# A change to a kernel

A Trainium2 kernel in raw Bass for eight cores. Each change is traced through the code before it is run; then its result is given, and at the end why.

## The inputs

From the reference program:

~~~python
kernel_name = 'mk_seq_postln_d1_jaxref_1024_d92851'
def setup_inputs(seed: int = 0):
    np.random.seed(seed)
    _w = jnp.asarray
    def _L0_attn_setup():
        import jax, jax.numpy as jnp
        import numpy as np
        import math
        D_MODEL = 1024
        N_HEADS = 16
        D_K = D_MODEL // N_HEADS
        MAX_REL = 32
        key = jax.random.key(seed)
        ks = jax.random.split(key, 8)
        B, S = (8, 1024)
        x = jax.random.normal(ks[0], (B, S, D_MODEL), dtype=jnp.float32)
        scale = 1.0 / math.sqrt(D_MODEL)
        Wq = jax.random.normal(ks[1], (D_MODEL, D_MODEL), dtype=jnp.float32) * scale
        Wk = jax.random.normal(ks[2], (D_MODEL, D_MODEL), dtype=jnp.float32) * scale
        Wv = jax.random.normal(ks[3], (D_MODEL, D_MODEL), dtype=jnp.float32) * scale
        Wo = jax.random.normal(ks[4], (D_MODEL, D_MODEL), dtype=jnp.float32) * scale
        b_o = jnp.zeros((D_MODEL,), dtype=jnp.float32)
        rel_k_emb = jax.random.normal(ks[5], (2 * MAX_REL + 1, D_K), dtype=jnp.float32) * 0.02
        rel_v_emb = jax.random.normal(ks[6], (2 * MAX_REL + 1, D_K), dtype=jnp.float32) * 0.02
        return {'x': x, 'Wq': Wq, 'Wk': Wk, 'Wv': Wv, 'Wo': Wo, 'b_o': b_o, 'rel_k_emb': rel_k_emb, 'rel_v_emb': rel_v_emb}
    _L0_attn_in = _L0_attn_setup()
    def _L0_ffn_setup():
        import jax, jax.numpy as jnp
        import numpy as np
        B, S, D_MODEL, D_HIDDEN = (4, 2048, 1024, 4096)
        def act_quant(x):
            scale = 127.0 / jnp.clip(jnp.max(jnp.abs(x), axis=-1, keepdims=True), 1e-05)
            return jnp.clip(jnp.round(x * scale), -128, 127) / scale
        def weight_quant(w):
            scale = 1.0 / jnp.clip(jnp.mean(jnp.abs(w)), 1e-05)
            return jnp.clip(jnp.round(w * scale), -1, 1) / scale
        def bit_linear(x, w):
            xq = x + jax.lax.stop_gradient(act_quant(x) - x)
            wq = w + jax.lax.stop_gradient(weight_quant(w) - w)
            return jnp.einsum('bsd,hd->bsh', xq, wq)
        def depthwise_conv1d(x_bcl, w, b):
            y = jax.lax.conv_general_dilated(x_bcl, w, window_strides=(1,), padding=[(1, 1)], dimension_numbers=('NCH', 'OIH', 'NCH'), feature_group_count=x_bcl.shape[1])
            return y + b[None, :, None]
        key = jax.random.key(seed)
        ks = jax.random.split(key, 5)
        lim1 = 1.0 / np.sqrt(D_MODEL)
        lim2 = 1.0 / np.sqrt(D_HIDDEN)
        limc = 1.0 / np.sqrt(3.0)
        return {'x': jax.random.normal(ks[0], (B, S, D_MODEL), dtype=jnp.float32), 'w1': jax.random.uniform(ks[1], (D_HIDDEN, D_MODEL), jnp.float32, -lim1, lim1), 'conv_w': jax.random.uniform(ks[2], (D_HIDDEN, 1, 3), jnp.float32, -limc, limc), 'conv_b': jax.random.uniform(ks[3], (D_HIDDEN,), jnp.float32, -limc, limc), 'w2': jax.random.uniform(ks[4], (D_MODEL, D_HIDDEN), jnp.float32, -lim2, lim2)}
    _L0_ffn_in = _L0_ffn_setup()
    _d = {
        "L0_attn_x": _L0_attn_in["x"],
        "L0_attn_Wq": _L0_attn_in["Wq"],
        "L0_attn_Wk": _L0_attn_in["Wk"],
        "L0_attn_Wv": _L0_attn_in["Wv"],
        "L0_attn_Wo": _L0_attn_in["Wo"],
        "L0_attn_b_o": _L0_attn_in["b_o"],
        "L0_attn_rel_k_emb": _L0_attn_in["rel_k_emb"],
        "L0_attn_rel_v_emb": _L0_attn_in["rel_v_emb"],
        "L0_ffn_w1": _L0_ffn_in["w1"],
        "L0_ffn_conv_w": _L0_ffn_in["conv_w"],
        "L0_ffn_conv_b": _L0_ffn_in["conv_b"],
        "L0_ffn_w2": _L0_ffn_in["w2"],
    }
    _x0 = _d["L0_attn_x"]
    _d["L0_attn_x"] = jax.random.normal(jax.random.fold_in(jax.random.key(seed), 1), (8, 2048, 1024), dtype=_x0.dtype)
    del _x0
    return _d
~~~

## The kernel

This version passes the check below. Parts that the changes do not touch are left out, as marked.

~~~python
import numpy as np
import concourse.bass as bass
import concourse.mybir as mybir
from contextlib import ExitStack
from concourse.bass_utils import run_bass_kernel_spmd
F32 = mybir.dt.float32
BF16 = mybir.dt.bfloat16
FP8 = mybir.dt.float8e4
AF = mybir.ActivationFunctionType
ALU = mybir.AluOpType
AX = mybir.AxisListType.X
RND_C = 1.5 * 2 ** 23
LOW = -3.0e38
S, D, H, DH = 2048, 1024, 16, 4096
NT, KC, HC = S // 128, D // 128, DH // 128
NPAIR = 32
LAG = 20
NSTEP = 16 * NPAIR + LAG
NPT = 6
WIN = 192
CW = WIN + 96
CPAD = 8 * CW + 96
LP = 320
USLOT = 4 * 128 * (LP + 1)
FSLOT = 8 * 128 * LP
SB_BYTES = 212832
ABS_AT = 24
WS_AT = 44
class Prog:
    def __init__(self):
        self.nc = bass.Bass("TRN2", target_bir_lowering=False)
        self._dram()
        self._sbuf()
        self._psum()
        self._count()
    def _dram(self):
# ... lines 37 to 42 left out
        self.wo_in = dt("wo_in", [D, D], F32, kind="ExternalInput")
        self.bo_in = dt("bo_in", [1, D], F32, kind="ExternalInput")
        self.rkt_in = dt("rkt_in", [64, 65], F32, kind="ExternalInput")
        self.rv_in = dt("rv_in", [65, 64], F32, kind="ExternalInput")
# ... lines 47 to 52 left out
        self.u_d = dt("u_d", [1, 4 * USLOT], BF16)
        self.w1q_d = dt("w1q_d", [128, KC * DH], FP8)
        self.w2q_d = dt("w2q_d", [128, HC * D], FP8)
        self.x1_d = dt("x1_d", [S, D], F32)
    def _sbuf(self):
        nc = self.nc
        arena = nc.alloc_sbuf_tensor("arena", [128, SB_BYTES], mybir.dt.uint8)
        base = nc.lookup_mloc(arena).addr
        top = [base]
        def at(name, cols, dtype, alias=None, rows=128):
            n = (cols * mybir.dt.size(dtype) + 31) & ~31
            off = top[0] if alias is None else alias
            if alias is None:
                top[0] += n
            return nc.alloc_sbuf_tensor_at(name, [rows, cols], dtype, offset=off)
        o_kt, o_qt, o_vh, o_vl, o_a = (base + 32768 * i for i in range(5))
        o_w = o_a + 65536
        top[0] = o_w
        self.kt = at("kt", 8 * S, BF16, o_kt)
        self.qt = at("qt", 8 * S, BF16, o_qt)
        self.vh = at("vh", NT * D, BF16, o_vh)
        self.vl = at("vl", NT * D, BF16, o_vl)
        self.xt = at("xt", KC * S, BF16, o_a)
        self.wk = at("wk", KC * D, BF16, o_a + 32768)
        self.wv = at("wv", KC * D, BF16, o_a + 32768)
        self.wq = at("wq", KC * D, BF16, o_a + 49152)
        K = 1024
        self.pt = at("pt", NPT * 1024, BF16, o_a)
        self.pw = at("pw", 8 * WIN, BF16, o_a + 12 * K)
        self.ut = at("ut", 2 * 1024, BF16, o_a + 15 * K)
        self.mrow = at("mrow", 2 * 512, BF16, o_a + 19 * K)
        self.mcol = at("mcol", 512, BF16, o_a + 21 * K)
        self.rec = at("rec", 512, F32, o_a + 22 * K)
        self.fbuf = at("fbuf", 2 * 8 * WIN, BF16, o_a + 53 * K)
        self.cb = [at("cb%d" % i, CPAD, BF16, o_a + o * K) for i, o in enumerate((24, 59, 48))]
        self.mx = at("mx", 2 * 48, F32, o_a + 29 * K)
        self.m8 = at("m8", 32, F32, o_a + 29 * K + 384)
        self.onesf = at("onesf", 128, F32, o_a + 29 * K + 512)
        self.xr = [at("xr%d" % i, D, F32, o) for i, o in enumerate(
            (o_w + 4 * K, o_w + 8 * K, o_a, o_a + 4 * K, o_a + 8 * K))]
        self.bob = at("bob", D, F32, o_w)
        self.wo = at("wo", KC * D, BF16, o_a + 32 * K)
        self.qtmp = at("qtmp", 2 * D, F32, o_a + 12 * K)
        self.xq = at("xq", 2 * D, BF16, o_a + 20 * K)
        self.w1q = at("w1q", KC * DH, FP8, o_kt)
        self.xq2 = at("xq2", HC * 512, BF16, o_qt)
        self.xqt = at("xqt", KC * S, BF16, o_vh)
        self.h2 = at("h2", HC * 512, F32, o_a)
        self.w2s = at("w2s", 3 * 4096, FP8, o_vl)
        self.y = at("y", 4 * D, F32, o_vl + 12 * K)
        self.acc2 = at("acc2", 2 * 512, F32, o_vl + 28 * K)
        self.habs = at("habs", 2048, F32, o_w + 4 * K)
        self.s2c = at("s2c", 4 * 128, F32, o_w)
        self.hal = at("hal", HC * 6, F32, o_w + 2048)
        self.cw = at("cw", 3 * HC, F32, o_w + 2816)
        self.cbi = at("cbi", HC, F32, o_w + 3200)
        self.st2 = at("st2", 4 * 12, F32, o_w + 3328)
        self.neg2 = at("neg2", 4, F32, o_w + 3520)
        self.wst = at("wst", 3 * 1024, F32)
        self.w16 = at("w16", 3 * 2048, BF16, o_w)
        self.zrow = at("zrow", 320, BF16, o_qt)
        self.rkt = at("rkt", 65, F32, o_qt + 640)
        self.rvd_st = at("rvd_st", 64, F32, o_qt + 928)
        self.ident = at("ident", 128, BF16)
        self.identf = at("identf", 128, F32)
        self.gk = at("gk", WIN, BF16)
        self.rvd = at("rvd", 128, BF16)
        self.dmix = at("dmix", 64, BF16)
        self.sel = [at("sel%d" % i, 128, BF16) for i in range(3)]
        self.onesb = at("onesb", 64, BF16)
        self.rv64 = at("rv64", 64, F32)
        self.rv0 = at("rv0", 64, F32)
        self.epsc = at("epsc", 1, F32)
        self.n2s = at("n2s", 16, F32)
        self.wsum = at("wsum", 64, F32)
        self.sw = at("sw", 10, F32)
        self.st = at("st", 2 * 22, F32, nc.lookup_mloc(self.gk).addr)
# ... lines 130 to 132 left out
    def _psum(self):
        nc = self.nc
        self.pss = [nc.alloc_psum_tensor("pss%d" % i, [128, 1024], F32) for i in range(3)]
        self.psc = nc.alloc_psum_tensor("psc", [128, 512], F32)
        self.psm = nc.alloc_psum_tensor("psm", [128, 512], F32)
    def bank(self, i):
        if i < 6:
            return self.pss[i // 2][:, (i % 2) * 512:(i % 2) * 512 + 512]
        return self.psc[:, :] if i == 6 else self.psm[:, :]
    def _count(self):
# ... lines 143 to 164 left out
    def rbank(self, j):
        return self.bank(j % 3)
    def ebank(self, j):
        return self.bank(3 + j % 3)
    def window(self, t):
        return (32 if t == 0 else 0), (160 if t == NT - 1 else WIN)
    def kinds(self, g, u):
        r = u - 4 * g
        if r <= -2:
            return ((1, 0, 512),)
        if r >= 3:
            return ((0, 0, 512),)
        c = 128 * (r + 1)
        return tuple(k for k in ((0, 0, c), (2, c, c + 128), (1, c + 128, 512)) if k[1] < k[2])
# ... lines 179 to 221 left out
    def gp_consts(self, e):
        s = self.sem
        e.wait_ge(s["c_set"], 2)
        e.affine_select(self.ident[:, :], self.ident[:, :], [[-1, 128]],
                        ALU.is_equal, 0.0, base=0, channel_multiplier=1)
        e.affine_select(self.identf[:, :], self.identf[:, :], [[-1, 128]],
                        ALU.is_equal, 0.0, base=0, channel_multiplier=1).then_inc(s["c_ident"], 1)
    def gp_load(self, e):
        s = self.sem
        def weight(dst, src, sem):
            for i in range(4):
                e.dma_start(out=dst[:, i * 2048:(i + 1) * 2048],
                            in_=bass.AP(src, i * 256 * D, [[D, 128], [128 * D, 2], [1, D]])
                            ).then_inc(s[sem], 16)
        def columns(nb):
            for i in range(2):
                e.dma_start(out=bass.AP(self.xt, i * 4 * S + nb * 512, [[KC * S, 128], [S, 4], [1, 512]]),
                            in_=bass.AP(self.xt_in, i * 512 * S + nb * 512, [[S, 128], [128 * S, 4], [1, 512]])
                            ).then_inc(s["x_in%d" % nb], 16)
# ... lines 241 to 251 left out
    def pe_proj(self, e):
        s = self.sem
        e.wait_ge(s["wk_in"], 64)
        for i in range(96):
# ... lines 256 to 258 left out
            if i < 64:
# ... lines 260 to 262 left out
                if i == 32:
                    e.wait_ge(s["wq_in"], 64)
                for kc in range(KC):
                    m = e.matmul(o, w[:, kc * D + p * 128: kc * D + p * 128 + 128],
                                 self.xt[:, kc * S + nb * 512: kc * S + nb * 512 + 512],
                                 start=(kc == 0), stop=(kc == KC - 1))
            else:
                tt, hf = (i - 64) // 2, i % 2
                if i == 64:
                    e.wait_ge(s["wv_in"], 64)
                for kc in range(KC):
                    m = e.matmul(o, self.xt[:, kc * S + tt * 128: kc * S + tt * 128 + 128],
                                 self.wv[:, kc * D + hf * 512: kc * D + hf * 512 + 512],
                                 start=(kc == 0), stop=(kc == KC - 1))
            m.then_inc(s["proj_ps"], 1)
    def on_act(self, i):
        return i < ABS_AT and i % 2 == 0
    def proj_free(self, e, i):
        if self.on_act(i):
            e.wait_ge(self.sem["proj_act"], i // 2 + 1)
        else:
            e.wait_ge(self.sem["proj_dve"], sum(1 for k in range(i + 1) if not self.on_act(k)))
    def proj_dst(self, i):
        t, nb, p = (self.kt if i < 32 else self.qt), (i % 32) // 8, i % 8
        return t[:, p * S + nb * 512: p * S + nb * 512 + 512]
    def act_proj(self, e):
        s = self.sem
        for i in range(0, ABS_AT, 2):
            e.wait_ge(s["proj_ps"], i + 1)
            e.activation(self.proj_dst(i), self.bank(i % 8), AF.Copy,
                         scale=1.0 if i < 32 else 0.125).then_inc(s["proj_act"], 1)
        for i in range(64):
            e.wait_ge(s["a_in%d" % (i % 3)], 16 * (i // 3 + 1))
            w = self.wst[:, i % 3 * 1024: i % 3 * 1024 + 1024]
            e.activation(w, w, AF.Abs, accum_out=self.wsum[:, i:i + 1]).then_inc(s["w_abs"], 1)
    def sp_abs(self, e):
        s = self.sem
        e.wait_ge(s["z_out"], 16 * 5)
        e.wait_ge(s["wq_in"], 64)
        for i in range(64):
            if i >= 3:
                e.wait_ge(s["w_abs"], i - 2)
            self.load_w(e, i, s["a_in%d" % (i % 3)])
    def load_w(self, e, i, sem):
        o = self.wst[:, i % 3 * 1024: i % 3 * 1024 + 1024]
        if i < 32:
            kc, c = i // 4, i % 4 * 1024
            e.dma_start(out=o, in_=self.w1_in[kc * 128:(kc + 1) * 128, c:c + 1024]).then_inc(sem, 16)
        else:
            hc = i - 32
            e.dma_start(out=o, in_=self.w2_in[hc * 128:(hc + 1) * 128, :]).then_inc(sem, 16)
    def dve_proj(self, e):
# ... lines 315 to 324 left out
        for i in range(64, 96):
            tt, hf = (i - 64) // 2, i % 2
            e.wait_ge(s["proj_ps"], i + 1)
            c = tt * D + hf * 512
            for dst, rv in ((self.vh, self.rv64), (self.vl, self.rv0)):
                v = e.tensor_add(dst[:, c:c + 512].rearrange("p (h d) -> p h d", d=64),
# ... lines 331 to 333 left out
    def q0(self, pr):
        return (pr % 8) * S + (pr // 8) * 512
    def pe_rel(self, e, pr, i):
        s = self.sem
        j = self.ej["F", pr, i]
        if j >= 3:
            e.wait_ge(s["e_done"], j - 2)
        hs = slice(i // 2 * 64, i // 2 * 64 + 64)
        for k in range(2):
            q = self.q0(pr) + (i % 2 * 2 + k) * 128
            m = e.matmul(self.ebank(j)[:, k * WIN:(k + 1) * WIN], self.qt[hs, q:q + 128], self.gk[hs, :],
                         start=(k == 0), stop=(k == 1))
        m.then_inc(s["e_ps"], 1)
    def band_part(self, T):
        pr, st = divmod(T, 16)
        tl, c = divmod(st, 4)
        t = (pr // 8) * 4 + tl
        w0, w1 = self.window(t)
        return max(128 * t - 32 + w0, 512 * c), min(128 * t - 32 + w1, 512 * c + 512)
    def pe_first(self, e, T):
# ... lines 354 to 358 left out
        for hp in range(2):
# ... lines 360 to 364 left out
            m = e.matmul(self.rbank(j), self.qt[hs, p + t * 128: p + t * 128 + 128],
                         self.kt[hs, p + c * 512: p + c * 512 + 512], start=True, stop=a >= b)
            if a >= b:
                m.then_inc(s["r_ps"], 1)
    def pe_first_band(self, e, T):
# ... lines 370 to 377 left out
        for hp in range(2):
            cb = 96 + (hp * 4 + tl) * CW + a - base
            e.matmul(self.rbank(2 * T + hp)[:, a - 512 * c: b - 512 * c], self.ident[:, :],
                     self.cb[pr % 3][:, cb: cb + b - a], start=False, stop=True).then_inc(s["r_ps"], 1)
    def near(self, pr, u):
        return [tl for tl in range(4) if abs(u - (pr // 8) * 4 - tl) <= 1]
# ... lines 384 to 405 left out
    def pe_second_band(self, e, pr, u):
        s = self.sem
        j = self.ej["S", pr, u]
        near = self.near(pr, u)
        for hp in range(2):
            for tl in near:
                cb = (hp * 4 + tl) * CW + 128 * (u - (pr // 8) * 4 - tl + 1)
                m = e.matmul(self.ebank(j + hp)[:, tl * 128:tl * 128 + 128],
                             self.cb[pr % 3][:, cb:cb + 128], self.ident[:, :], start=False, stop=(tl == near[-1]))
            if near:
                m.then_inc(s["e_ps"], 1)
# ... lines 417 to 443 left out
    def pe_mrow(self, e, pr):
        s = self.sem
        j = self.ej["M", pr, 0]
        e.wait_ge(s["e_done"], j - 2)
        e.wait_ge(s["m"], 8 * (pr + 1))
        for tl in range(4):
            m = e.matmul(self.ebank(j)[:, tl * 128:tl * 128 + 128], self.mcol[:, tl * 128:tl * 128 + 128],
                         self.ident[:, :], start=True, stop=True)
        m.then_inc(s["e_ps"], 1)
# ... lines 453 to 471 left out
    def pe_band(self, e, pr):
        s = self.sem
        for hp in range(2):
            e.wait_ge(s["ut%d" % hp], 32 * (pr + 1))
            for blk in range(2):
                ub = hp * 1024 + blk * 512
                m = e.matmul(self.psc[hp * 64:hp * 64 + 64, :], self.rvd[:, blk * 64:blk * 64 + 64],
                             self.ut[:, ub:ub + 512], start=False, stop=(blk == 1))
        m.then_inc(s["av"], 1)
    def pe_attention(self, e):
# ... lines 482 to 489 left out
        for T in range(NSTEP + 1):
# ... lines 491 to 508 left out
            if T == WS_AT + 2:
# ... lines 510 to 512 left out
                e.matmul(self.ebank(j)[:, 0:2], self.onesf[:, :], self.sw[:, 6:8],
                         start=True, stop=True).then_inc(s["e_ps"], 1)
            if u == 0 and b >= 1:
                self.pe_av(e, b - 1, 15)
# ... lines 517 to 521 left out
    def act_rel(self, e, pr, i):
        s = self.sem
        j = self.ej["F", pr, i]
        e.wait_ge(s["e_ps"], j + 1)
        if pr >= 2 and i == 0:
            e.wait_ge(s["f_out"], 32 * (pr - 1))
        o = ((pr % 2) * 8 + 2 * i) * WIN
        e.activation(self.fbuf[:, o:o + 2 * WIN], self.ebank(j)[:, 0:2 * WIN], AF.Copy).then_inc(s["e_done"], 1)
    def act_exp(self, e, pr, u, hp):
        s = self.sem
        j, n = self.ej["S", pr, u] + hp, 16 * pr + u
        e.wait_ge(s["e_ps"], j + 1)
        if n >= NPT:
            e.wait_ge(s["avs"], n - NPT + 1)
        o = n % NPT * 1024 + hp * 512
        e.activation(self.pt[:, o:o + 512], self.ebank(j), AF.Exp).then_inc(s["e_done"], 1)
    def act_window(self, e, pr, i):
        s = self.sem
        j, hp = self.ej["W", pr, i], i // 2
        e.wait_ge(s["e_ps"], j + 1)
        if i % 2 == 0:
            e.wait_ge(s["u_out%d" % hp], 16 * pr)
        for k in range(2):
            n = 2 * i + k
            w0, w1 = self.window((pr // 8) * 4 + n % 4)
            a = e.activation(self.pw[:, n * WIN + w0:n * WIN + w1], self.ebank(j)[:, k * WIN + w0:k * WIN + w1],
                             AF.Exp, bias=self.m8[:, 24 + n:25 + n])
        a.then_inc(s["e_done"], 1)
    def act_mrow(self, e, pr):
        s = self.sem
        j = self.ej["M", pr, 0]
        e.wait_ge(s["e_ps"], j + 1)
        if pr >= 2:
            e.wait_ge(s["av"], pr - 1)
        o = pr % 2 * 512
        e.activation(self.mrow[:, o:o + 512], self.ebank(j), AF.Copy).then_inc(s["e_done"], 1)
    def act_ln(self, e, pr):
        s = self.sem
        e.wait_ge(s["avs"], 16 * pr + 16)
        if pr:
            e.wait_ge(s["nrm"], pr)
        e.activation(self.rec[:, :], self.psm[:, :], AF.Ln).then_inc(s["ln"], 1)
    def act_inv(self, e, pr):
        s = self.sem
        e.wait_ge(s["ln"], 2 * pr + 1)
        e.activation(self.rec[:, :], self.rec[:, :], AF.Exp, scale=-1.0).then_inc(s["ln"], 1)
# ... lines 568 to 593 left out
    def mxcol(self, pr, hp, tl, c):
        return ((pr % 2 * 2 + hp) * 4 + tl) * 6 + c
# ... lines 596 to 619 left out
        def col(i):
            return bass.AP(self.mcol, i, [[512, 128], [64, 2], [128, 4]])
# ... lines 622 to 640 left out
    def dve_normalise(self, e, pr):
        s = self.sem
        e.wait_ge(s["av"], pr + 1)
        e.wait_ge(s["ln"], 2 * pr + 2)
        q = self.q0(pr)
        e.tensor_mul(self.qt[:, q:q + 512], self.psc[:, :], self.rec[:, :]).then_inc(s["nrm"], 1)
# ... lines 647 to 683 left out
    def dve_wscale(self, e):
        s, sw = self.sem, self.sw
        e.wait_ge(s["e_done"], self.ej["ws", 0, 0] + 1)
        e.tensor_scalar(sw[:, 0:2], sw[:, 8:10], 1.0 / (D * DH), 1e-5, ALU.mult,
                        ALU.max).then_inc(s["w_sc"], 2)
        e.wait_ge(s["w_sc"], 3)
        e.reciprocal(sw[:, 2:4], sw[:, 0:2]).then_inc(s["w_sc"], 1)
        e.tensor_scalar(sw[:, 4:6], sw[:, 0:2], 1.0 / 127.0, None, ALU.mult).then_inc(s["w_sc"], 1)
    def gp_ternary(self, e):
# ... lines 693 to 697 left out
        for i in range(64):
# ... lines 699 to 709 left out
            if i < 32:
                e.dma_start(out=self.w1q_d[:, i * 1024:(i + 1) * 1024], in_=o).then_inc(s["w_out%d" % m], 16)
            else:
                e.dma_start(out=bass.AP(self.w2q_d, (i - 32) * 512, [[HC * D, 128], [HC * 512, 2], [1, 512]]),
                            in_=o.rearrange("p (a c) -> p a c", c=512)).then_inc(s["w_out%d" % m], 16)
            if 2 <= i + 1 < 63 and i + 2 >= 3:
                n = i + 2
                e.wait_ge(s["w_out%d" % (n % 3)], 16 * (n // 3))
                self.load_w(e, n, s["w_in%d" % (n % 3)])
    def sp_rel_out(self, e, pr, hp):
        s = self.sem
        e.wait_ge(s["e_done"], self.ej["F", pr, 2 * hp + 1] + 1)
        if pr >= 2 and hp == 0:
            e.wait_ge(s["c_skew%d" % ((pr - 2) % 3)], 32 * ((pr - 2) // 3 + 1))
        par = pr % 2
        e.dma_start(out=bass.AP(self.f_d, par * FSLOT + hp * 4 * 128 * LP, [[LP, 128], [128 * LP, 4], [1, WIN]]),
                    in_=bass.AP(self.fbuf, (par * 8 + 4 * hp) * WIN, [[16 * WIN, 128], [WIN, 4], [1, WIN]])
                    ).then_inc(s["f_out"], 16)
    def sp_rel_back(self, e, pr):
        s, par = self.sem, pr % 2
        e.wait_ge(s["f_out"], 32 * (pr + 1))
        if pr >= 3:
            e.wait_ge(s["av"], pr - 2)
        for hp in range(2):
            e.dma_start(out=bass.AP(self.cb[pr % 3], 96 + 4 * hp * CW, [[CPAD, 128], [CW, 4], [1, WIN]]),
                        in_=bass.AP(self.f_d, par * FSLOT + hp * 4 * 128 * LP + 127,
                                    [[LP - 1, 128], [128 * LP, 4], [1, WIN]])).then_inc(s["c_skew%d" % (pr % 3)], 16)
    def sp_window(self, e, pr, hp):
        s, par = self.sem, pr % 2
        e.wait_ge(s["e_done"], self.ej["W", pr, 2 * hp + 1] + 1)
        if pr == 24 and hp == 0:
            e.wait_ge(s["a_set"], 2)
        if pr >= 2:
            e.wait_ge(s["ut%d" % hp], 32 * (pr - 1))
        e.dma_start(out=bass.AP(self.u_d, (par * 2 + hp) * USLOT + 127, [[LP, 128], [128 * (LP + 1), 4], [1, WIN]]),
                    in_=bass.AP(self.pw, hp * 4 * WIN, [[8 * WIN, 128], [WIN, 4], [1, WIN]])
                    ).then_inc(s["u_out%d" % hp], 16)
    def sp_band(self, e, pr, hp):
        s, par = self.sem, pr % 2
        e.wait_ge(s["u_out%d" % hp], 16 * (pr + 1))
        if pr:
            e.wait_ge(s["av"], pr)
        for blk in range(2):
            o = hp * 1024 + blk * 512
            e.dma_start(out=self.ut[:, o:o + 512],
                        in_=bass.AP(self.u_d, (par * 2 + hp) * USLOT + blk * 128, [[LP + 1, 512], [1, 128]]),
                        transpose=True).then_inc(s["ut%d" % hp], 16)
    def sp_attention(self, e):
        s = self.sem
        e.wait_ge(s["proj_dve"], 96 - ABS_AT // 2)
        e.wait_ge(s["a_set"], 1)
        for hp in range(2):
            self.sp_rel_out(e, 0, hp)
        self.sp_rel_back(e, 0)
        for a in range(NPAIR + 1):
            b = a - 1
            if a + 1 < NPAIR:
                for hp in range(2):
                    self.sp_rel_out(e, a + 1, hp)
            if b >= 0:
                self.sp_window(e, b, 0)
            if a + 1 < NPAIR:
                self.sp_rel_back(e, a + 1)
            if b >= 0:
                self.sp_window(e, b, 1)
                for hp in range(2):
                    self.sp_band(e, b, hp)
    def gp_oproj(self, e):
        s = self.sem
        e.wait_ge(s["bo_in"], 16)
        for tt in range(NT):
            x = self.xr[tt % 5][:, :]
            e.wait_ge(s["xr_in%d" % (tt % 5)], 16 * (tt // 5 + 1))
            e.tensor_add(x, x, self.bob[:, :]).then_inc(s["xb"], 1)
    def sp_x(self, e, tt):
        e.dma_start(out=self.xr[tt % 5][:, :],
                    in_=self.x_in[tt * 128:(tt + 1) * 128, :]).then_inc(self.sem["xr_in%d" % (tt % 5)], 16)
    def sp_oproj(self, e):
        s = self.sem
        for m in range(3):
            e.wait_ge(s["w_out%d" % m], 16 * ((66 - m) // 3))
        e.dma_start(out=self.bob[:, :], in_=bass.AP(self.bo_in, 0, [[0, 128], [1, D]])).then_inc(s["bo_in"], 16)
        self.sp_x(e, 0)
        self.sp_x(e, 1)
        e.wait_ge(s["av"], NPAIR)
        for tt in range(2, 5):
            self.sp_x(e, tt)
        e.wait_ge(s["nrm"], NPAIR)
        for i in range(4):
            e.dma_start(out=self.w1q[:, i * 8192:(i + 1) * 8192],
                        in_=self.w1q_d[:, i * 8192:(i + 1) * 8192]).then_inc(s["w1q_in"], 16)
        for tt in range(NT):
            m = tt % 5
            e.wait_ge(s["xh"], tt + 1)
            e.dma_start(out=self.x1_d[tt * 128:(tt + 1) * 128, :], in_=self.xr[m][:, :]).then_inc(s["x1_out%d" % m], 16)
            e.wait_ge(s["xq1"], tt + 1)
            e.dma_start(out=self.xqt[:, :].rearrange("p (k t) -> p k t", t=S)[:, :, tt * 128:(tt + 1) * 128],
                        in_=self.xq[:, tt % 2 * D: tt % 2 * D + D], transpose=True).then_inc(s["xqt%d" % (tt % 2)], 16)
            if tt + 5 < NT:
                e.wait_ge(s["x1_out%d" % m], 16 * (tt // 5 + 1))
                self.sp_x(e, tt + 5)
        e.wait_ge(s["xb"], NT)
        e.dma_start(out=self.cw[:, :], in_=self.cw_in[:, :]).then_inc(s["cwb_in"], 16)
        e.dma_start(out=self.cbi[:, :], in_=self.cb_in[:, :]).then_inc(s["cwb_in"], 16)
    def pe_oproj(self, e):
        s = self.sem
        e.wait_ge(s["wo_in"], 64)
        e.wait_ge(s["nrm"], NPAIR)
        for tt in range(NT):
            if tt >= 3:
                e.wait_ge(s["z"], tt - 2)
            for hf in range(2):
                for kc in range(KC):
                    m = e.matmul(self.pss[tt % 3][:, hf * 512:(hf + 1) * 512],
                                 self.qt[:, kc * S + tt * 128: kc * S + tt * 128 + 128],
                                 self.wo[:, kc * D + hf * 512: kc * D + hf * 512 + 512],
                                 start=(kc == 0), stop=(kc == KC - 1))
            m.then_inc(s["o_ps"], 1)
    def st1(self, tt, i, n=1):
        return self.st[:, tt % 2 * 22 + i:tt % 2 * 22 + i + n]
    def dve_sum1(self, e, tt):
        s = self.sem
        x = self.xr[tt % 5][:, :]
        e.wait_ge(s["o_ps"], tt + 1)
        e.wait_ge(s["xb"], tt + 1)
        e.tensor_add(x, self.pss[tt % 3][:, :], x).then_inc(s["z"], 1)
        e.wait_ge(s["z"], tt + 1)
        e.bn_stats(self.st1(tt, 0, 6), x[:, 0:512])
        e.bn_stats(self.st1(tt, 6, 6), x[:, 512:1024]).then_inc(s["bn"], 1)
        e.wait_ge(s["bn"], 2 * tt + 1)
        e.bn_aggr(self.st1(tt, 12, 2), self.st1(tt, 0, 12).rearrange("p (a c) -> p a c", c=6)).then_inc(s["bn"], 1)
    def dve_inv1(self, e, tt):
        s = self.sem
        e.wait_ge(s["sd1"], tt + 1)
        e.reciprocal(self.st1(tt, 15), self.st1(tt, 14)).then_inc(s["n1"], 1)
        e.wait_ge(s["n1"], 5 * tt + 1)
        e.scalar_tensor_tensor(self.st1(tt, 16), self.st1(tt, 12), -1.0, self.st1(tt, 15), ALU.mult,
                               ALU.mult).then_inc(s["n1"], 1)
    def dve_scale1(self, e, tt):
        s = self.sem
        e.wait_ge(s["xh"], tt + 1)
        e.tensor_reduce(self.st1(tt, 17), self.xr[tt % 5][:, :], axis=AX, op=ALU.max,
                        apply_absolute_value=True).then_inc(s["n1"], 1)
        e.wait_ge(s["n1"], 5 * tt + 3)
        e.tensor_scalar(self.st1(tt, 18), self.st1(tt, 17), 1e-5, 1.0 / 127.0, ALU.max, ALU.mult).then_inc(s["n1"], 1)
        e.wait_ge(s["n1"], 5 * tt + 4)
        e.tensor_scalar(self.st1(tt, 20), self.st1(tt, 18), self.sw[:, 0:1], None, ALU.mult)
        e.reciprocal(self.st1(tt, 19), self.st1(tt, 18)).then_inc(s["n1"], 1)
    def dve_quant1(self, e, tt):
        s = self.sem
        e.wait_ge(s["qt1"], tt + 1)
        if tt >= 2:
            e.wait_ge(s["xqt%d" % (tt % 2)], 16 * (tt // 2))
        e.tensor_scalar(self.xq[:, tt % 2 * D: tt % 2 * D + D], self.qtmp[:, tt % 2 * D: tt % 2 * D + D], RND_C,
                        self.st1(tt, 20), ALU.subtract, ALU.mult).then_inc(s["xq1"], 1)
    def dve_norm1(self, e):
        for i in range(NT + 2):
            if 1 <= i <= NT:
                self.dve_inv1(e, i - 1)
            if i < NT:
                if i >= 2:
                    e.wait_ge(self.sem["n1"], 5 * (i - 1))
                    self.dve_quant1(e, i - 2)
                    e.wait_ge(self.sem["xq1"], i - 1)
                self.dve_sum1(e, i)
            elif i >= 2:
                self.dve_quant1(e, i - 2)
            if 1 <= i <= NT:
                self.dve_scale1(e, i - 1)
    def act_norm1(self, e):
        s = self.sem
        for i in range(NT + 1):
            if i >= 1:
                x = self.xr[(i - 1) % 5][:, :]
                e.wait_ge(s["n1"], 5 * (i - 1) + 2)
                e.activation(x, x, AF.Identity, bias=self.st1(i - 1, 16), scale=self.st1(i - 1, 15)).then_inc(s["xh"], 1)
            if i < NT:
                e.wait_ge(s["bn"], 2 * i + 2)
                e.activation(self.st1(i, 14), self.st1(i, 13), AF.Sqrt, bias=self.epsc[:, :]).then_inc(s["sd1"], 1)
            if i >= 1:
                e.wait_ge(s["n1"], 5 * i)
                e.wait_ge(s["xh"], i)
                if i >= 3:
                    e.wait_ge(s["xq1"], i - 2)
                e.activation(self.qtmp[:, (i - 1) % 2 * D: (i - 1) % 2 * D + D], self.xr[(i - 1) % 5][:, :], AF.Identity,
                             bias=self.rndc[:, :], scale=self.st1(i - 1, 19)).then_inc(s["qt1"], 1)
    def f1bank(self, f):
        return (self.pss[0][:, 0:512], self.pss[0][:, 512:1024], self.pss[1][:, 0:512])[f % 3]
    def f2bank(self, tl):
        return (self.pss[1][:, 512:1024], self.pss[2][:, 0:512], self.pss[2][:, 512:1024], self.psc[:, :])[tl]
    def sp_w2(self, e, q):
        s = self.sem
        if q >= 3:
            e.wait_ge(s["f2"], q - 2)
        c = q % 8 * 4096
        e.dma_start(out=self.w2s[:, q % 3 * 4096: q % 3 * 4096 + 4096],
                    in_=self.w2q_d[:, c:c + 4096]).then_inc(s["w2_in%d" % (q % 3)], 16)
    def sp_ffn(self, e):
# ... lines 908 to 910 left out
        for m in range(5):
            e.wait_ge(s["x1_out%d" % m], 16 * ((NT - m + 4) // 5))
        for q in range(3):
            self.sp_w2(e, q)
# ... lines 915 to 931 left out
    def pe_f1(self, e, f):
        s = self.sem
        b, hc = f // HC, f % HC
        if f >= 3:
            e.wait_ge(s["cv"], 2 * (f - 2))
        for kc in range(KC):
            m = e.matmul(self.f1bank(f), self.w1q[:, kc * DH + hc * 128: kc * DH + hc * 128 + 128],
                         self.xqt[:, kc * S + b * 512: kc * S + b * 512 + 512],
                         start=(kc == 0), stop=(kc == KC - 1))
        m.then_inc(s["f1"], 1)
    def pe_f2(self, e, b, j, c):
# ... lines 943 to 963 left out
    def pe_f2_one(self, e, q, i, tl):
        hc = q % 4 * 8 + i
        return e.matmul(self.f2bank(tl), self.xq2[:, hc * 512 + tl * 128: hc * 512 + tl * 128 + 128],
                        self.w2s[:, q % 3 * 4096 + i * 512: q % 3 * 4096 + i * 512 + 512],
                        start=(hc == 0), stop=(hc == HC - 1))
    def pe_scale2(self, e, b):
# ... lines 970 to 978 left out
        for tl in range(4):
            m = e.matmul(self.psm[:, tl * 128:(tl + 1) * 128], self.acc2[:, tl * 128:(tl + 1) * 128],
                         self.identf[:, :], start=True, stop=True, is_transpose=True)
        m.then_inc(s["am_T"], 1)
        if b < 3:
            self.pe_f1(e, n + 1)
        e.wait_ge(s["s2"], 4 * (b + 1))
        for tl in range(4):
            m = e.matmul(self.psm[:, tl * 128:(tl + 1) * 128], self.s2c[:, tl * 128:(tl + 1) * 128],
                         self.identf[:, :], start=True, stop=True)
        m.then_inc(s["s2_ps"], 1)
        if b < 3:
            self.pe_f1(e, n + 2)
    def pe_ffn(self, e):
        s = self.sem
        e.wait_ge(s["w1q_in"], 64)
        e.wait_ge(s["z"], NT)
        e.wait_ge(s["xqt0"], 16 * 7)
        e.wait_ge(s["xqt1"], 16 * 6)
        for hc in range(HC):
            for kc in range(KC):
                m = e.matmul(self.psm[:, hc * 6:hc * 6 + 6], self.w1q[:, kc * DH + hc * 128: kc * DH + hc * 128 + 128],
                             bass.AP(self.xqt, kc * S + 511, [[KC * S, 128], [512, 3], [1, 2]]),
                             start=(kc == 0), stop=(kc == KC - 1))
        m.then_inc(s["hal_ps"], 1)
        for m in range(2):
# ... lines 1005 to 1014 left out
    def act_ident(self, e, f):
        s = self.sem
        b, hc = f // HC, f % HC
        e.wait_ge(s["f1"], f + 1)
        if b:
            e.wait_ge(s["q"], HC * (b - 1) + hc // 2 * 2 + 2)
        e.activation(self.h2[:, hc * 512:(hc + 1) * 512], self.f1bank(f), AF.Identity,
                     bias=self.cbi[:, hc:hc + 1], scale=self.cw[:, HC + hc:HC + hc + 1]).then_inc(s["id"], 1)
    def act_silu(self, e, b, v):
        s = self.sem
        e.wait_ge(s["hl"], 16 * b + v + 1)
        h = self.h2[:, v * 1024:(v + 1) * 1024]
        e.activation(h, h, AF.Silu).then_inc(s["si"], 1)
# ... lines 1028 to 1041 left out
    def act_ffn(self, e):
        s = self.sem
        e.wait_ge(s["cwb_in"], 32)
        for m in range(2):
            e.wait_ge(s["x1_out%d" % m], 16 * ((NT - m + 4) // 5))
        for b in range(4):
            for j in range(8):
# ... lines 1049 to 1070 left out
    def act_sd2(self, e, b):
        s = self.sem
        e.wait_ge(s["n2"], 18 * b + 16)
        e.activation(self.n2s[:, 8:12], bass.AP(self.n2s, 1, [[16, 128], [2, 4]]), AF.Sqrt,
                     bias=self.epsc[:, :]).then_inc(s["sd2"], 1)
    def act_norm2(self, e, b, tl):
        s = self.sem
        if tl == 0:
            e.wait_ge(s["n2"], 18 * b + 18)
        y = self.y[:, tl * D:(tl + 1) * D]
        e.activation(y, y, AF.Identity, bias=self.neg2[:, tl:tl + 1],
                     scale=self.n2s[:, 12 + tl:13 + tl]).then_inc(s["yn"], 1)
# ... lines 1083 to 1095 left out
    def dve_halo(self, e, b, v):
        s = self.sem
        e.wait_ge(s["cv"], 2 * (b * HC + 2 * v + 2))
        h = self.h2[:, v * 1024:(v + 1) * 1024].rearrange("p (c t) -> p c t", t=512)
        hal = self.hal[:, v * 12:(v + 1) * 12].rearrange("p (c t) -> p c t", t=6)
        if b:
            i = e.tensor_add(h[:, :, 0:1], h[:, :, 0:1], hal[:, :, 2 * b - 2:2 * b - 1])
        if b < 3:
            i = e.tensor_add(h[:, :, 511:512], h[:, :, 511:512], hal[:, :, 2 * b + 1:2 * b + 2])
        i.then_inc(s["hl"], 1)
    def dve_absmax(self, e, b, v):
        s = self.sem
        a = self.acc2[:, :]
        e.wait_ge(s["sa"], 16 * b + v + 1)
        if v >= 2:
            e.wait_ge(s["ab"], 16 * b + v - 1)
        e.tensor_max(a, a, self.habs[:, v % 2 * 1024:v % 2 * 1024 + 1024]).then_inc(s["ab"], 1)
    def dve_fold(self, e, b):
        s = self.sem
        e.wait_ge(s["ab"], 16 * b + 15)
        e.tensor_max(self.acc2[:, 0:512], self.acc2[:, 0:512], self.acc2[:, 512:1024]).then_inc(s["ab"], 1)
# ... lines 1117 to 1130 left out
    def dve_mul2(self, e, b, p):
        s = self.sem
        if p == 0:
            e.wait_ge(s["s2_ps"], b + 1)
        h = self.h2[:, p * 1024:(p + 1) * 1024].rearrange("p (c t) -> p c t", t=512)
        e.tensor_mul(h, h, bass.AP(self.psm, 0, [[512, 128], [0, 2], [1, 512]])).then_inc(s["qm"], 2)
    def dve_rnd2(self, e, b, p):
        s = self.sem
        if p == 0 and b:
            e.wait_ge(s["f2"], 8 * b)
        e.wait_ge(s["qm"], HC * b + 2 * p + 2)
        e.tensor_scalar(self.xq2[:, p * 1024:(p + 1) * 1024], self.h2[:, p * 1024:(p + 1) * 1024], RND_C, RND_C,
                        ALU.add, ALU.subtract).then_inc(s["q"], 2)
    def dve_out(self, e, b, hf, tl):
        s = self.sem
        e.wait_ge(s["f2"], 8 * b + 4 * hf + 4 + (tl if b == 3 and hf else 0))
        if hf == 0:
            e.wait_ge(s["y_in%d" % tl], 16 * (b + 1))
        y = self.y[:, tl * D + hf * 512: tl * D + hf * 512 + 512]
        e.scalar_tensor_tensor(y, self.f2bank(tl), self.a2[b % 2][:, tl:tl + 1], y, ALU.mult,
                               ALU.add).then_inc(s["ev"], 1)
    def dve_part2(self, e, b, hf, tl):
        s = self.sem
        e.wait_ge(s["ev"], 8 * b + 4 * hf + tl + 1)
        if b and hf == 0 and tl == 0:
            e.wait_ge(s["n2"], 18 * b)
        o = tl * 12 + hf * 6
        e.bn_stats(self.st2[:, o:o + 6], self.y[:, tl * D + hf * 512: tl * D + hf * 512 + 512]).then_inc(s["n2"], 1)
    def dve_stats2(self, e, b):
        s, n2 = self.sem, self.n2s
        k = 18 * b + 4
        for tl in range(4):
            self.dve_part2(e, b, 1, tl)
        e.wait_ge(s["n2"], k + 4)
        if b:
            e.wait_ge(s["yn"], 4 * b)
        for tl in range(4):
            e.bn_aggr(n2[:, 2 * tl:2 * tl + 2],
                      self.st2[:, tl * 12:tl * 12 + 12].rearrange("p (a c) -> p a c", c=6)).then_inc(
                          s["n2"], 2)
    def dve_inv2(self, e, b):
        s, n2 = self.sem, self.n2s
        e.wait_ge(s["sd2"], b + 1)
        e.reciprocal(n2[:, 12:16], n2[:, 8:12]).then_inc(s["n2"], 1)
        e.wait_ge(s["n2"], 18 * b + 17)
        e.scalar_tensor_tensor(self.neg2[:, :], bass.AP(self.n2s, 0, [[16, 128], [2, 4]]), -1.0, n2[:, 12:16],
                               ALU.mult, ALU.mult).then_inc(s["n2"], 1)
# ... lines 1178 to 1216 left out
                if conv:
                    self.dve_halo(e, b, 2 * j)
                if b >= 2 and j == 0:
                    self.dve_stats2(e, b - 2)
                if b >= 2 and j == 1:
                    self.dve_inv2(e, b - 2)
                if conv:
                    self.dve_tap(e, b, t + 2, 0)
                if quant:
                    self.dve_rnd2(e, b - 1, t + 3)
                if conv and j:
                    self.dve_absmax(e, b, 2 * j - 1)
                if conv:
                    self.dve_tap(e, b, t + 2, 2)
                    self.dve_tap(e, b, t + 3, 0)
                if conv:
                    self.dve_tap(e, b, t + 3, 2)
                    self.dve_halo(e, b, 2 * j + 1)
                if b and j == 6:
                    for tl in range(4):
                        self.dve_part2(e, b - 1, 0, tl)
            if b < 4:
                self.dve_absmax(e, b, 14)
                if b:
                    for tl in range(4):
                        self.dve_out(e, b - 1, 1, tl)
                self.dve_absmax(e, b, 15)
                self.dve_fold(e, b)
                self.dve_scale2(e, b)
        for tl in range(4):
            self.dve_out(e, 3, 1, tl)
        self.dve_stats2(e, 3)
        self.dve_inv2(e, 3)
    SEMS = """c_in c_set c_ready c_ident z_out a_set wk_in wq_in wv_in wo_in x_in0 x_in1 x_in2 x_in3
        proj_ps proj_act proj_dve a_in0 a_in1 a_in2 w_abs w_sc w_in0 w_in1 w_in2 w_tern w_out0 w_out1 w_out2
        r_ps mx m mlow e_ps e_done f_out c_skew0 c_skew1 c_skew2 avs av ln nrm u_out0 u_out1 ut0 ut1
        bo_in xr_in0 xr_in1 xr_in2 xr_in3 xr_in4 xb o_ps z bn n1 xh qt1 xq1 sd1 sd2
        x1_out0 x1_out1 x1_out2 x1_out3 x1_out4 xqt0 xqt1 w1q_in
        cwb_in hal_ps hl_pre f1 id cv0 cv hl si sa ab am_T s2 s2_ps qm q f2 ev n2 yn
        w2_in0 w2_in1 w2_in2 y_in0 y_in1 y_in2 y_in3 out0 out1 out2 out3""".split()
    def build(self):
        nc = self.nc
        self.a2 = [self.q2[:, 12:16], self.q2[:, 16:20]]
        with ExitStack() as ctx:
            self.sem = {n: ctx.enter_context(nc.semaphore("s_" + n)) for n in self.SEMS}
            block = ctx.enter_context(nc.Block())
            @block.tensor
            def _(e):
                self.pe_proj(e)
                self.pe_attention(e)
                self.pe_oproj(e)
                self.pe_ffn(e)
            @block.scalar
            def _(e):
                self.act_proj(e)
                self.act_attention(e)
                self.act_norm1(e)
                self.act_ffn(e)
            @block.vector
            def _(e):
                self.dve_consts(e)
                self.dve_proj(e)
                self.dve_attention(e)
                self.dve_norm1(e)
                self.dve_ffn(e)
            @block.sync
            def _(e):
                self.sp_consts(e)
                self.sp_abs(e)
                self.sp_attention(e)
                self.sp_oproj(e)
                self.sp_ffn(e)
            @block.gpsimd
            def _(e):
                self.gp_load(e)
                self.gp_ternary(e)
                self.gp_oproj(e)
        return nc
_PROG_CACHE = {}
def get_nc():
    if "nc" not in _PROG_CACHE:
        _PROG_CACHE["nc"] = Prog().build()
    return _PROG_CACHE["nc"]
def kernel(L0_attn_x, L0_attn_Wq, L0_attn_Wk, L0_attn_Wv, L0_attn_Wo, L0_attn_b_o,
# ... lines 1301 to 1306 left out
    shared = {
# ... lines 1308 to 1310 left out
        "wo_in": np.ascontiguousarray(np.asarray(L0_attn_Wo, f).T),
        "bo_in": np.ascontiguousarray(L0_attn_b_o, f).reshape(1, D),
        "rkt_in": np.ascontiguousarray(np.asarray(L0_attn_rel_k_emb, f).T),
        "rv_in": np.ascontiguousarray(L0_attn_rel_v_emb, f),
# ... lines 1315 to 1328 left out
~~~

## The check

Each version is built for the chip and then run in the instruction-level simulator with its race detector on. The run must end, and the outputs must be finite and agree with the reference within bounds. A version can fail by a data race, a semaphore race, a deadlock, NaN or inf, wrong values, a read of memory that it has not written, or a refusal by the build. The simulator fills memory that was never written with NaN and refuses most reads of bytes that still belong to an earlier tile. The race detector takes semaphore waits and drains, with what follows from them, as order. Queue order serves between TensorE's matmuls and transposes, except in the row-tile case below; on another engine it does not order a compute instruction's write after an earlier compute instruction's read, whatever the distance. It also counts as data races, when nothing orders them, two engines on one PSUM bank and 32-partition quadrant, reads included; two matmuls from different row tiles of one tiling mode into one bank and quadrant; and two Pool instructions in which different Q7 cores both read or both write the same 16 partitions, the cores being counted from each operand's start partition. A wait on an engine's compute instruction covers its earlier compute instructions. Most reads of SBUF or PSUM bytes last written under another tensor's name are refused, padding included.

## Change 1, to the kernel above

~~~diff
--- before.py
+++ after.py
@@ -90,7 +90,10 @@
         self.onesf = at("onesf", 128, F32, o_a + 29 * K + 512)
         self.xr = [at("xr%d" % i, D, F32, o) for i, o in enumerate(
             (o_w + 4 * K, o_w + 8 * K, o_a, o_a + 4 * K, o_a + 8 * K))]
-        self.bob = at("bob", D, F32, o_w)
+        self.bob = at("bob", D, F32, o_w + 4 * K)
+        self.bop = at("bop", 2 * D, BF16, o_w + 8 * K)
+        self.bo3 = at("bo3", D, BF16, o_w)
+        self.ones3 = at("ones3", 128, BF16, o_w + 2 * K)
         self.wo = at("wo", KC * D, BF16, o_a + 32 * K)
         self.qtmp = at("qtmp", 2 * D, F32, o_a + 12 * K)
         self.xq = at("xq", 2 * D, BF16, o_a + 20 * K)
@@ -776,11 +779,21 @@
                     self.sp_band(e, b, hp)
     def gp_oproj(self, e):
         s = self.sem
+        for m in range(3):
+            e.wait_ge(s["w_out%d" % m], 16 * ((66 - m) // 3))
+        e.memset(self.ones3[:, :], 1.0)
+        e.memset(self.bo3[:, :], 0.0).then_inc(s["bo"], 1)
+        e.wait_ge(s["bo"], 1)
         e.wait_ge(s["bo_in"], 16)
-        for tt in range(NT):
-            x = self.xr[tt % 5][:, :]
-            e.wait_ge(s["xr_in%d" % (tt % 5)], 16 * (tt // 5 + 1))
-            e.tensor_add(x, x, self.bob[:, :]).then_inc(s["xb"], 1)
+        for i in range(2):
+            part = self.bop[:, i * D:(i + 1) * D]
+            e.tensor_copy(part, self.bob[:, :]).then_inc(s["bo"], 1)
+            e.wait_ge(s["bo"], 3 * i + 2)
+            e.tensor_copy(self.bo3[32 * i:32 * i + 1, :], part[32 * i:32 * i + 1, :]).then_inc(s["bo"], 1)
+            e.wait_ge(s["bo"], 3 * i + 3)
+            e.tensor_sub(self.bob[:, :], self.bob[:, :], part).then_inc(s["bo"], 1)
+            e.wait_ge(s["bo"], 3 * i + 4)
+        e.tensor_copy(self.bo3[64:65, :], self.bob[64:65, :]).then_inc(s["bo"], 1)
     def sp_x(self, e, tt):
         e.dma_start(out=self.xr[tt % 5][:, :],
                     in_=self.x_in[tt * 128:(tt + 1) * 128, :]).then_inc(self.sem["xr_in%d" % (tt % 5)], 16)
@@ -789,6 +802,7 @@
         for m in range(3):
             e.wait_ge(s["w_out%d" % m], 16 * ((66 - m) // 3))
         e.dma_start(out=self.bob[:, :], in_=bass.AP(self.bo_in, 0, [[0, 128], [1, D]])).then_inc(s["bo_in"], 16)
+        e.wait_ge(s["bo"], 8)
         self.sp_x(e, 0)
         self.sp_x(e, 1)
         e.wait_ge(s["av"], NPAIR)
@@ -808,22 +822,25 @@
             if tt + 5 < NT:
                 e.wait_ge(s["x1_out%d" % m], 16 * (tt // 5 + 1))
                 self.sp_x(e, tt + 5)
-        e.wait_ge(s["xb"], NT)
+        e.wait_ge(s["o_ps"], NT)
         e.dma_start(out=self.cw[:, :], in_=self.cw_in[:, :]).then_inc(s["cwb_in"], 16)
         e.dma_start(out=self.cbi[:, :], in_=self.cb_in[:, :]).then_inc(s["cwb_in"], 16)
     def pe_oproj(self, e):
         s = self.sem
         e.wait_ge(s["wo_in"], 64)
+        e.wait_ge(s["bo"], 8)
         e.wait_ge(s["nrm"], NPAIR)
         for tt in range(NT):
             if tt >= 3:
                 e.wait_ge(s["z"], tt - 2)
             for hf in range(2):
                 for kc in range(KC):
-                    m = e.matmul(self.pss[tt % 3][:, hf * 512:(hf + 1) * 512],
+                    e.matmul(self.pss[tt % 3][:, hf * 512:(hf + 1) * 512],
                                  self.qt[:, kc * S + tt * 128: kc * S + tt * 128 + 128],
                                  self.wo[:, kc * D + hf * 512: kc * D + hf * 512 + 512],
-                                 start=(kc == 0), stop=(kc == KC - 1))
+                                 start=(kc == 0), stop=False)
+                m = e.matmul(self.pss[tt % 3][:, hf * 512:(hf + 1) * 512], self.ones3[:, :],
+                             self.bo3[:, hf * 512:hf * 512 + 512], start=False, stop=True)
             m.then_inc(s["o_ps"], 1)
     def st1(self, tt, i, n=1):
         return self.st[:, tt % 2 * 22 + i:tt % 2 * 22 + i + n]
@@ -831,7 +848,7 @@
         s = self.sem
         x = self.xr[tt % 5][:, :]
         e.wait_ge(s["o_ps"], tt + 1)
-        e.wait_ge(s["xb"], tt + 1)
+        e.wait_ge(s["xr_in%d" % (tt % 5)], 16 * (tt // 5 + 1))
         e.tensor_add(x, self.pss[tt % 3][:, :], x).then_inc(s["z"], 1)
         e.wait_ge(s["z"], tt + 1)
         e.bn_stats(self.st1(tt, 0, 6), x[:, 0:512])
@@ -1250,7 +1267,7 @@
     SEMS = """c_in c_set c_ready c_ident z_out a_set wk_in wq_in wv_in wo_in x_in0 x_in1 x_in2 x_in3
         proj_ps proj_act proj_dve a_in0 a_in1 a_in2 w_abs w_sc w_in0 w_in1 w_in2 w_tern w_out0 w_out1 w_out2
         r_ps mx m mlow e_ps e_done f_out c_skew0 c_skew1 c_skew2 avs av ln nrm u_out0 u_out1 ut0 ut1
-        bo_in xr_in0 xr_in1 xr_in2 xr_in3 xr_in4 xb o_ps z bn n1 xh qt1 xq1 sd1 sd2
+        bo_in xr_in0 xr_in1 xr_in2 xr_in3 xr_in4 bo o_ps z bn n1 xh qt1 xq1 sd1 sd2
         x1_out0 x1_out1 x1_out2 x1_out3 x1_out4 xqt0 xqt1 w1q_in
         cwb_in hal_ps hl_pre f1 id cv0 cv hl si sa ab am_T s2 s2_ps qm q f2 ev n2 yn
         w2_in0 w2_in1 w2_in2 y_in0 y_in1 y_in2 y_in3 out0 out1 out2 out3""".split()
~~~

### Trace

1. The diff, hunk by hunk.
 - `_sbuf`: `bob` moves from `o_w` to `o_w + 4 * K`. New are `bop` (2·1024 bf16, 4096 B, at `o_w + 8 * K`), `bo3` (2048 B at `o_w`) and `ones3` (256 B at `o_w + 2 * K`).
 - `gp_oproj`: adds waits on `w_out0..2`, two memsets and a three-way bf16 split of `bob` counted on `bo`. The sixteen adds with `xb` go.
 - `sp_oproj`: waits `bo` 8 before `sp_x(0)`. The last wait becomes `o_ps` NT.
 - `pe_oproj`: waits `bo` 8. Each half gets a ninth matmul, `ones3` by `bo3`.
 - `dve_sum1`: waits `xr_in` in place of `xb`.
 - `SEMS`: `xb` is replaced by `bo`.

2. Addresses. When `wst` is placed, `top[0]` is still `o_w`, since every earlier call passes an alias. So `wst` and `w16` (each 12288 B) take `o_w`..`o_w`+12K. In that range, `bo3` is 0..2048, `ones3` 2048..2304, `bob` 4096..8192 (exactly `xr0`) and `bop` 8192..12288 (exactly `xr1`). Later users are `s2c` 0..2048, `hal` 2048..2816, `cw` 2816..3200, `cbi` 3200..3328, `st2` and `neg2` from 3328, and `habs` 4096..12288. Nothing grows, because every new tensor has an alias. The four new ranges do not overlap one another.

3. Can Pool's memsets hit live ternary staging? The new waits are 16·((66−m)//3): 22, 21 and 21 DMAs for m = 0, 1, 2, in total 64, which is every chunk of `gp_ternary`. Each out-DMA reads its staged result, so 64 complete out-DMAs follow the loads and the computation that fed them. The middle of `gp_ternary` is left out, but its out-DMAs and counts are printed. `load_w` there stops at n = 63, so no load without a following store remains. The memsets of bytes 0..2304, and `bop`'s later write, come after all of that. SP has the same three waits before it writes `bob`.

4. Pool's count on `bo`, by hand. `memset(ones3)` has no increment; `memset(bo3)` makes 1, and the wait is 1.
 - i = 0: the copy to part 0 makes 2, wait 3·0+2 = 2. The copy of row 0 makes 3, wait 3. The subtraction makes 4, wait 4.
 - i = 1: the copy makes 5, wait 5. The copy of row 32 makes 6, wait 6. The subtraction makes 7, wait 7.
 - The last copy, row 64, makes 8.
 SP and PE wait for 8, which only that copy can complete. All increments come from one engine, and each intermediate wait has exactly one way to be met.

5. Are the narrow Pool copies a race between Q7 cores? `bo3[32:33]` starts at partition 32, so by the checker's counting from the start partition core 0 handles a row that core 2 handled in the full-height memset and in the copy to `part`. The Trainium skill, in its GPSIMD reference, warns that successive Pool instructions are no barrier between cores and asks for a wait on the producer's semaphore.
 The memset of `bo3` is closed by `e.wait_ge(s["bo"], 1)`. The copy into `part` is closed by wait 3i+2. The row read of `part` against the subtraction's full-height read is closed by wait 3i+3. The subtraction's write of `bob` against the row-64 read is closed by `e.wait_ge(s["bo"], 3 * i + 4)` at i = 1, value 7. After the row-64 copy no Pool instruction is left, since `gp_oproj` is last in the block. The two memsets are full height and touch separate bytes.

6. Write after read on Pool. The copy reads `bob`, then the subtraction writes it: wait 2 (then 5) stands between. The subtraction is in place with the same access pattern, and the next copy reads `bob` after wait 4. Part 1 is other bytes than part 0. This closes too.

7. Legality on Pool. All operands are in SBUF. The copies are fp32 to bf16 and bf16 to bf16; the subtraction mixes fp32 and bf16 inputs into an fp32 output. Start partitions are 0, 32 and 64, and shapes agree: [128, 1024] or [1, 1024]. The Trainium skill names an equal-dtype condition only for the exact integer add and describes the ordinary elementwise path as computing in fp32. No printed line contradicts the operand mix, though the builder's own test is not visible.

8. Names and first reads. `bob` is written by the broadcast DMA under `bob`, and Pool reads it after `bo_in` 16. `bop` is written by copies before its reads. `bo3` is filled on all 128 partitions and 1024 columns, then three rows are replaced under the same name. `ones3` is filled completely. The matmuls therefore read no staging leftovers. `xr0` and `xr1` are wholly rewritten by `sp_x` before DVE reads them.

9. Does `sp_x(0)` or `sp_x(1)` overwrite a `bob` or `bop` still in use? The SP line `e.wait_ge(s["bo"], 8)` precedes both. The eighth increment is the last read of `bob` and covers Pool's earlier instructions, including the last reads of `bop`. Closed.

10. PE. `e.wait_ge(s["bo"], 8)` precedes all new reads and covers the memset of `ones3` as well. For tt = 0, hf = 0: kc = 0 has start, kc = 1..7 accumulate with stop False, then `ones3` by `bo3[:, 0:512]` accumulates with stop True. hf = 1 does the same in the next bank. Every bank holds one group, K is 128 throughout, and no row tile is involved. The new `m` is the last matmul of hf = 1 and carries `o_ps`, so DVE sees both halves. tt = 8 and tt = 15 use `pss[2]` and `pss[0]`, after `z` 6 and 13 respectively.
 Value: the ones column sums rows 0, 32 and 64 and 125 zero rows, which is high part plus residual plus second residual, i.e. the bias to about fp32. The setup gives `b_o` as zeros, so the sum is exactly zero here.

11. DVE. `dve_sum1` waits `xr_in(tt%5)` for 16·(tt//5+1): tt = 0 needs 16, tt = 7 needs 32 on `xr_in2`, tt = 15 needs 64 on `xr_in0`. Could a later load fill the count early? `sp_x(tt+5)` is issued only after `xh` tt+1 and `x1_out`, and ACT's `xh` follows DVE's own `z` through the statistics. So one load per semaphore is in flight, and it starts after DVE's wait passed. Only the DMA writes `x` before the sum; the Pool write that `xb` guarded is gone.

12. Waits lost with `xb`. SP's last wait protected `bob` from the `cw` and `cbi` loads. Those bytes, 2816..3328, no longer belong to `bob`, and `ones3` ends at 2304. SP already had `w_out` for the staging there. For `st2`, `neg2`, `hal` and `s2c`, DVE reaches staging through `o_ps`, which follows PE's wait for `bo` 8, itself after Pool's `w_out` waits. `hal` over `ones3` and `s2c` over `bo3` are written in the FFN phase, beyond DVE's `o_ps` 16, the last bias matmul. The writers of `hal` and `s2c` are partly left out, yet DVE's program puts them after `dve_norm1`.

13. Deadlock? Pool waits `w_out` from its own DMAs, then `bo_in` from SP. SP issues that DMA after `sp_attention` with no need of `bo`. Pool then reaches 8 alone. SP and PE wait for 8 afterwards; PE has finished attention by then, and no attention step needs the bias. SP's new `o_ps` 16 is already implied by `xh` 16. No cycle forms. A remaining use of `xb` in an unprinted function would fail at build; none is printed.

14. Weighing. No certain or possible fault was found. The riskiest new accesses are Pool's one-row copies at partitions 32 and 64, closed by the `bo` waits of step 5, and the reuse of `bob` and `bop` as `xr0` and `xr1`, closed by SP's wait for 8. What remains is the unseen builder test on the mixed subtraction. The forecast is a pass.

Verdict before the run: it passes the check (chance of passing: 88 in 100).

### Result

The version passed the check.

## Why change 1 passed

A near version failed with a data race:

~~~text
RaceCondition: Serialization hazard (Pool instruction with Q7 core 0 reading SBUF partitions 32-47 then Pool instruction with Q7 core 2 reading SBUF partitions 32-47): the earlier instruction is Pool instruction #357 and engine Pool is only synchronized with Pool instructions through #356 when the current instruction issues; two Q7 cores both reading, or both writing, the same 16 SBUF partitions at the same time can corrupt data and hang the Pool engine (seen on trn2 hardware). Make the Pool engine wait for the earlier instruction's completion before it issues the current one.
Earlier instruction:
[cut]
~~~

From that version to this one:

~~~diff
--- before.py
+++ after.py
@@ -784,12 +784,14 @@
         e.memset(self.ones3[:, :], 1.0)
         e.memset(self.bo3[:, :], 0.0).then_inc(s["bo"], 1)
+        e.wait_ge(s["bo"], 1)
         e.wait_ge(s["bo_in"], 16)
         for i in range(2):
             part = self.bop[:, i * D:(i + 1) * D]
             e.tensor_copy(part, self.bob[:, :]).then_inc(s["bo"], 1)
-            e.wait_ge(s["bo"], 2 * i + 2)
-            e.tensor_copy(self.bo3[32 * i:32 * i + 1, :], part[32 * i:32 * i + 1, :])
+            e.wait_ge(s["bo"], 3 * i + 2)
+            e.tensor_copy(self.bo3[32 * i:32 * i + 1, :], part[32 * i:32 * i + 1, :]).then_inc(s["bo"], 1)
+            e.wait_ge(s["bo"], 3 * i + 3)
             e.tensor_sub(self.bob[:, :], self.bob[:, :], part).then_inc(s["bo"], 1)
-            e.wait_ge(s["bo"], 2 * i + 3)
+            e.wait_ge(s["bo"], 3 * i + 4)
         e.tensor_copy(self.bo3[64:65, :], self.bob[64:65, :]).then_inc(s["bo"], 1)
     def sp_x(self, e, tt):
@@ -801,5 +803,5 @@
             e.wait_ge(s["w_out%d" % m], 16 * ((66 - m) // 3))
         e.dma_start(out=self.bob[:, :], in_=bass.AP(self.bo_in, 0, [[0, 128], [1, D]])).then_inc(s["bo_in"], 16)
-        e.wait_ge(s["bo"], 6)
+        e.wait_ge(s["bo"], 8)
         self.sp_x(e, 0)
         self.sp_x(e, 1)
@@ -827,5 +829,5 @@
         s = self.sem
         e.wait_ge(s["wo_in"], 64)
-        e.wait_ge(s["bo"], 6)
+        e.wait_ge(s["bo"], 8)
         e.wait_ge(s["nrm"], NPAIR)
         for tt in range(NT):
~~~

The easiest place to break is Pool's bias split, where the same 16 partitions are handled by different Q7 cores in neighbouring instructions. At i = 1 the copy `e.tensor_copy(self.bo3[32 * i:32 * i + 1, :], part[32 * i:32 * i + 1, :])` has operands starting at partition 32, so core 0 reads partitions 32-47. The next instruction, `e.tensor_sub(self.bob[:, :], self.bob[:, :], part)`, starts at partition 0, so core 2 reads them.

In the near version that copy had no increment, and no wait stood between it and the subtraction. The message names core 0 reading, then core 2 reading, on partitions 32-47, with Pool synchronized only through the instruction before the earlier one. The printed part of the message does not name the operands, but this copy is the only printed Pool instruction whose operands start at partition 32, and the full-height subtraction is the next one after it.

The passing version adds `.then_inc(s["bo"], 1)` to the copy and `e.wait_ge(s["bo"], 3 * i + 3)` after it: at i = 1 the copy makes 6 and the wait is for 6. At i = 0 the copy starts at partition 0, so no two cores meet there.

The message gives the rule on two cores reading the same 16 partitions; the GPSIMD skill page separately says consecutive Pool instructions are no barrier between cores. The chip was not run.

The trace in hindsight. Step 5 decided the case: it counted the cores from the start partition and closed the row read of `part` against the subtraction's full-height read with wait 3i+3, the pair that fits the near version's message. Step 4's counts hold: 1 for the memset, 2 to 4 for i = 0, 5 to 7 for i = 1, 8 for the last copy. The pass settles the open doubt of steps 7 and 14 on the mixed fp32 and bf16 subtraction for the build and the simulator only. Step 3 leans on the partly left-out `gp_ternary`, and step 12 on unprinted writers of `hal` and `s2c`; the pass contradicts neither.

To carry over. When a Pool change mixes full-height operands with row slices that start at another partition, count the Q7 cores from each start and check that a completion wait or an explicit drain separates any two instructions, neighbours or not, whose different cores both read or both write the same 16 partitions.
